# A change to a kernel

A Trainium2 kernel in Tile. Each change is traced through the code before it is run; then its result is given, and at the end why.

## The inputs

From the reference program:

~~~python
kernel_name = 'mk_conv_seq_d2_conv_nchw1024_94f0dd'
~~~

The reference program's inputs, by name, type and shape:

~~~text
x: float32 [4, 1024, 32, 32]
L0_conv_w_qkv: float32 [3072, 1024]
L0_conv_b_qkv: float32 [3072]
L0_conv_q_norm_w: float32 [1024]
L0_conv_k_norm_w: float32 [1024]
L0_conv_w_proj: float32 [1024, 1024]
L0_conv_norm_out_w: float32 [1024]
L1_conv_w1: float32 [256, 1024, 1, 1]
L1_conv_b1: float32 [256]
L1_conv_g1: float32 [256]
L1_conv_be1: float32 [256]
L1_conv_w2: float32 [256, 256, 3, 3]
L1_conv_b2: float32 [256]
L1_conv_g2: float32 [256]
L1_conv_be2: float32 [256]
L1_conv_w3: float32 [1024, 256, 1, 1]
L1_conv_b3: float32 [1024]
L1_conv_g3: float32 [1024]
L1_conv_be3: float32 [1024]
L1_conv_residual_scale: float32 [1]
~~~

## The kernel

This version passes the check below. Parts that the changes do not touch are left out, as marked.

~~~python
from collections import deque
from contextlib import ExitStack
import numpy as np
import concourse.bass as bass
import concourse.tile as tile
from concourse import mybir
from concourse.masks import make_identity
from concourse._compat import with_exitstack
F32 = mybir.dt.float32
AF = mybir.ActivationFunctionType
ALU = mybir.AluOpType
AX = mybir.AxisListType
PSUM = bass.MemoryType.PSUM
DRAM = bass.MemoryType.DRAM
P = 128
B, C, H, W = 4, 1024, 32, 32
N = H * W
NT = C // P
HD = 64
NHP = C // (2 * HD)
CH = 512
NCH = N // CH
FB = P
NFB = C // FB
PL = 256
NPT = PL // P
EPS_RMS = 1e-6
EPS_BN = 1e-5
WQ, WK, WV, WP, W1 = 0, NFB, 2 * NFB, 3 * NFB, 4 * NFB
# ... lines 30 to 34 left out
COL = {}
_at = 0
for _name, _n in _COLS:
    COL[_name] = _at
    _at += _n
NVEC = _at
SWAP = [i ^ 1 for i in range(32)]
NH = NT // 2
NG = NT // 2
QH = P // 4
SUMS = ("S2", "S1", "S3", "S4")
OUTER = ("A11", "A12", "S2", "S3", "S1", "S4", "A22")
TARGET = ("22", "11", "12", "21", "22", "12", "21")
QT = CH // 2
DEN_MIN, DEN_MAX = 1e-9, 1e15
@with_exitstack
def layers_kernel(ctx, tc, x, wblk, w2, w3, vecs, cos, sin, out):
    nc = tc.nc
    flag = ctx.enter_context(tc.tile_pool(name="flag", bufs=1))
    bad = flag.tile([1, 1], mybir.dt.int32, name="bad")
    program(tc, x, wblk, w2, w3, vecs, cos, sin, out, bad)
    shifted = nc.values_load(bad[0:1, 0:1], min_val=0, max_val=P)
    with tc.If(shifted > 0):
        program(tc, x, wblk, w2, w3, vecs, cos, sin, out, None)
@with_exitstack
def program(ctx, tc, x, wblk, w2, w3, vecs, cos, sin, out, bad):
    nc = tc.nc
    u = "f" if bad is not None else "s"
    ctx.enter_context(tc.manual_schedule(engines={mybir.EngineType.PE}))
    const = ctx.enter_context(tc.tile_pool(name=f"const{u}", bufs=1))
    dram = ctx.enter_context(tc.tile_pool(name=f"dram{u}", bufs=1, space=DRAM))
    x1d = dram.tile([NT, P, B * N], F32, name=f"x1d{u}")
    h1d = dram.tile([NPT, P, B * N], F32, name=f"h1d{u}")
    ones = const.tile([P, P], F32, name="ones")
    nc.vector.memset(ones, 1.0)
    eps_rms = const.tile([P, 1], F32, name="eps_rms")
    nc.vector.memset(eps_rms, EPS_RMS)
    eps_q = const.tile([P, 1], F32, name="eps_q")
    nc.vector.memset(eps_q, HD * EPS_RMS)
    eps_bn = const.tile([P, 1], F32, name="eps_bn")
    nc.vector.memset(eps_bn, EPS_BN)
    vec = const.tile([P, NVEC], F32, name="vec")
    nc.gpsimd.dma_start(vec, vecs)
    def col(name, i=0):
        return vec[:, COL[name] + i : COL[name] + i + 1]
    wqk = const.tile([P, NT], F32, name="wqk")
    nc.vector.tensor_tensor(
        wqk, vec[:, COL["qw"] : COL["qw"] + NT], vec[:, COL["kw"] : COL["kw"] + NT], ALU.mult
    )
    alpha = const.tile([P, 1], F32, name="alpha")
    sp = [const.tile([P, 1], F32, name=f"sp{i}") for i in range(5)]
    nc.vector.tensor_scalar(sp[0], col("rs"), -1.0, None, ALU.mult)
    nc.vector.tensor_tensor(sp[0], sp[0], col("rs"), ALU.min)
    nc.scalar.activation(sp[1], sp[0], AF.Exp)
    nc.vector.tensor_scalar(sp[2], sp[1], 1.0, None, ALU.add)
    nc.scalar.activation(sp[3], sp[2], AF.Ln)
    nc.vector.tensor_scalar(sp[2], sp[2], -1.0, None, ALU.add)
    nc.vector.tensor_scalar(sp[4], sp[2], 0.0, None, ALU.is_equal)
    nc.vector.tensor_tensor(sp[2], sp[2], sp[4], ALU.add)
    nc.vector.tensor_tensor(sp[3], sp[3], sp[4], ALU.add)
    nc.vector.reciprocal(sp[2], sp[2])
    nc.vector.tensor_tensor(sp[3], sp[3], sp[2], ALU.mult)
    nc.vector.tensor_tensor(sp[3], sp[3], sp[1], ALU.mult)
    nc.vector.tensor_scalar(alpha, col("rs"), 0.0, None, ALU.max)
    nc.vector.tensor_tensor(alpha, alpha, sp[3], ALU.add)
# ... lines 100 to 106 stand in the diff
    with tc.tile_pool(name=f"st{u}", bufs=2) as st, ExitStack() as s:
        tp = s.enter_context(tc.tile_pool(name=f"tp{u}", bufs=1))
        kp = s.enter_context(tc.tile_pool(name=f"kp{u}", bufs=1))
        wring = s.enter_context(tc.tile_pool(name=f"wring{u}", bufs=8))
        tmp = s.enter_context(tc.tile_pool(name=f"tmp{u}", bufs=4))
        big = s.enter_context(tc.tile_pool(name=f"big{u}", bufs=3))
        acc = s.enter_context(tc.tile_pool(name=f"acc{u}", bufs=2))
        inner = s.enter_context(ExitStack())
        kv = inner.enter_context(tc.tile_pool(name=f"kv{u}", bufs=1))
        xp = inner.enter_context(tc.tile_pool(name=f"xp{u}", bufs=1))
        cosT = tp.tile([P, N], F32, tag="cos", name="cosT")
        sinT = tp.tile([P, N], F32, tag="sin", name="sinT")
        ident = None
        if bad is None:
# ... lines 121 to 123 left out
        half = [slice(c * CH, (c + 1) * CH) for c in range(NCH)]
        psum = {}
        open_pools = ExitStack()
        def psum_for(stage):
            open_pools.close()
            psum.clear()
            sizes = {
                "proj": [("o1", [P, CH], 4), ("o2", [P, CH], 4)],
                "att": [("sc", [P, 2, CH], 3), ("cx", [P, CH], 1), ("dn", [P, CH], 1)],
            }[stage]
            for name, shape, bufs in sizes:
                pool = open_pools.enter_context(
                    tc.tile_pool(name=f"{name}{u}{nc.next_id()}", bufs=bufs, space=PSUM, reuse_waits="tile")
# ... lines 137 to 141 left out
        def temp(name):
            return tmp.tile([P, CH], F32, tag="tmp", name=name)
        def big_temp(name):
            return big.tile([P, N], F32, tag="big", name=name)
        def load_x(b, c, rows=range(NT)):
            for i in rows:
                nc.sync.dma_start(xs[b][:, i, half[c]], x[b, i * P : (i + 1) * P, half[c]])
        def chunk(name):
            return wring.tile([P, NH, P], F32, tag="w", name=name)
        def flat(t):
            return t.rearrange("p a b -> p (a b)")
# ... lines 153 to 156 left out
        def operands(b, base, g, name):
            at = base // NT * NG + g
# ... lines 159 to 163 left out
            a11, a12 = (block(base, g, ih, f"{name}_1{ih}") for ih in range(2))
            a21, a22 = (block(base, g + NG, ih, f"{name}_2{ih}") for ih in range(2))
            s1 = chunk(f"w_{name}_s1")
            nc.vector.tensor_tensor(s1, a21, a22, ALU.add)
            nc.vector.tensor_tensor(a21, a11, a21, ALU.subtract)
            nc.vector.tensor_tensor(a11, s1, a11, ALU.subtract)
            nc.vector.tensor_tensor(a12, a12, a11, ALU.subtract)
            spend(4 * TT)
            for o, t in enumerate((a11, s1, a21, a12)):
                nc.gpsimd.dma_start(wd[at, o], flat(t))
            return [a11, s1, a21, a12, a22]
        TT = 0.21
        later, waiting = [], deque()
        pace = {"at": 0, "room": 0.0}
        def spend(cost):
            pace["room"] -= cost
        def after(n, step):
            later.append((pace["at"] + n, step))
        def product_done(share=1.0):
            pace["at"] += share
            pace["room"] = min(pace["room"] + share, 1.2)
            due = [s for at, s in later if at <= pace["at"]]
            later[:] = [(at, s) for at, s in later if at > pace["at"]]
            for step in due:
                step()
            while waiting and pace["room"] > 0:
                next_waiting()
        def next_waiting():
            cost, step = waiting.popleft()
            spend(cost)
            step()
        def rest(leave=0):
            while later or len(waiting) > leave:
                product_done()
        def sums(ts, bs, i):
            at, low = slice(i, i + 2), slice(i + NH, i + NH + 2)
            b11, b12, b21, b22 = (bs[:, r, h] for r in (at, low) for h in half)
            t1, t2, t4 = (t[:, at, :] for t in ts)
            nc.vector.tensor_tensor(t1, b12, b11, ALU.subtract)
            nc.vector.tensor_tensor(t2, b22, t1, ALU.subtract)
            nc.vector.tensor_tensor(b12, b22, b12, ALU.subtract)
            nc.vector.tensor_tensor(t4, b21, t2, ALU.subtract)
        def queue_sums(ts, bs):
            for i in range(0, NH, 2):
                waiting.append((7 * TT, lambda i=i: sums(ts, bs, i)))
        def project(b, base, bs, ts, outs, bias, squares, tokens, tag, w1=None):
            right = {
                "A11": lambda i: bs[:, i, half[0]], "A12": lambda i: bs[:, i + NH, half[0]],
                "S2": lambda i: ts[1][:, i, :], "S1": lambda i: ts[0][:, i, :],
                "S3": lambda i: bs[:, i, half[1]], "S4": lambda i: bs[:, i + NH, half[1]],
                "A22": lambda i: ts[2][:, i, :],
            }
            def product(o, w, name, first, last):
                r = right[name]
                if not tokens:
                    for i in range(NH):
                        nc.tensor.matmul(
                            o, w[:, i, :], r(i), start=first and i == 0, stop=last and i == NH - 1,
# ... lines 222 to 224 left out
                for t in range(CH // P):
                    at = slice(t * P, (t + 1) * P)
# ... lines 227 to 233 left out
            def take(out, o, c):
                if bias is None or c is None:
                    nc.scalar.copy(out, shaped(o))
                else:
                    nc.scalar.activation(out, o, AF.Identity, bias=col(bias, c))
            def add(out, o, c):
                spend(TT)
                if bias is None:
                    nc.vector.tensor_tensor(out, shaped(o), out, ALU.add)
                else:
                    nc.vector.scalar_tensor_tensor(out, o, col(bias, c), out, ALU.add, ALU.add)
            def add_sbuf(out, t):
                spend(TT)
                nc.vector.tensor_tensor(out, shaped(t), out, ALU.add)
            if w1 is None:
                w1 = [block(base, g, ih, f"{tag}_{b}_{g}_{ih}") for ih in range(2) for g in range(NG)]
            w2, mine = {}, {}
            for g in range(NG):
                o = mine[g] = bank("o1", f"pa_{tag}_{b}_{g}")
                product(o, w1[g], "A11", True, False)
                take(outs(g)[0], o, None)
                product_done()
            for g in range(NG):
                c11 = outs(g)[0]
# ... lines 258 to 264 stand in the diff
            for g in range(NG):
                n = f"{tag}_{b}_{g}"
                _, c12, c21, c22 = outs(g)
                o, w = mine[g], w2[g]
                product(o, w[0], "S2", False, False)
                take(c12, o, None)
                product_done()
                o2 = bank("o2", f"pc_{n}")
                product(o2, w[1], "S1", True, False)
                p5 = temp(f"p5_{n}")
                nc.scalar.activation(p5, o2, AF.Identity, bias=col(bias, g + NG)) if bias else nc.scalar.copy(p5, o2)
                product_done()
                if g + 1 < NG:
                    w2[g + 1] = operands(b, base, g + 1, f"{tag}_{b}_{g + 1}b")
                product(o, w[2], "S3", False, False)
                take(c22, o, None)
                after(1, lambda c22=c22, p5=p5: add_sbuf(c22, p5))
                after(3, lambda c22=c22: squares(c22, 1))
                product_done()
                product(o2, w[3], "S4", False, True)
                after(1, lambda c12=c12, o2=o2, g=g: add(c12, o2, g))
                after(2, lambda c12=c12: squares(c12, 1))
                product_done()
                product(o, w[4], "A22", False, True)
                take(c21, o, g + NG)
                squares(c21, 0)
                product_done()
        def quarters(of, ob, tb, oq, tq, tokens=False):
# ... lines 293 to 331 stand in the diff
                    for i in range(2):
                        at = dict(start=first and q == 0 and i == 0, stop=last and q == 1 and i == 1)
                        if tokens:
                            nc.tensor.matmul(
                                o[:, q].rearrange("p (g f) -> p g f", g=2), r[:, i, q * P : (q + 1) * P],
                                wt[:, :, i, :], skip_group_check=True, **at,
                            )
                        else:
                            nc.tensor.matmul(o[:, q], wt[:, q, i, :], r[:, i, :], skip_group_check=True, **at)
            def b_(k, iq, tq):
                return right(k, iq, tq)
            def inner(k, part):
                t1, t2, t3, t4 = t_[k] = room(k)
                spend(2 * TT)
                if part == 0:
                    nc.vector.tensor_tensor(t1, b_(k, 0, 1), b_(k, 0, 0), ALU.subtract)
                    nc.vector.tensor_tensor(t2, b_(k, 1, 1), t1, ALU.subtract)
                else:
                    nc.vector.tensor_tensor(t3, b_(k, 1, 1), b_(k, 0, 1), ALU.subtract)
                    nc.vector.tensor_tensor(t4, b_(k, 1, 0), t2, ALU.subtract)
            def bank2(kind, name):
                return bank(kind, name).rearrange("p (q e) -> p q e", q=2)
            def target(k, oq, tq):
                ob, tb = (int(i) - 1 for i in TARGET[k])
# ... lines 356 to 358 left out
            def add(out, a, b):
# ... lines 360 to 367 left out
            def whole(c, h):
                ob, tb = (int(i) - 1 for i in c)
# ... lines 370 to 398 left out
            for k in range(len(OUTER)):
# ... lines 400 to 404 left out
                ob = banks_[k][2] = bank2("o2", f"p5_{n}_{k}")
# ... lines 406 to 414 left out
                after(2 * H2, lambda k=k, p5=p5: add_to(k, 1, 1, p5))
# ... lines 416 to 419 left out
                mm(ob, w[k][5], b_(k, 1, 1), False, True)
                after(2 * H2, lambda k=k, ob=ob: add_to(k, 0, 1, ob))
                product_done(H2)
                mm(o, w[k][6], t_[k][3], False, True)
                if k > 4:
                    after(2 * H2, lambda k=k, o=o: add(target(k, 1, 0), target(k, 1, 0), o))
                else:
                    nc.scalar.copy(part(k, 1, 0), o)
                after(2 * H2, lambda k=k: outer_done(k))
                product_done(H2)
        def qk_proj(b, base, bs, ts, bias, dst, tag, w1=None, two=None):
            total = acc.tile([P, N], F32, tag="tot", name=f"sq{tag}_{b}")
# ... lines 432 to 438 stand in the diff
                    nc.scalar.activation(total[:, half[c]], at, AF.Square, bias=bias)
# ... lines 440 to 448 stand in the diff
                after(0.5, more)
            if two is None:
                project(b, base, bs, ts, outs, bias, squares, False, tag, w1)
                return total
            def ready(c):
                ob, tb = (int(i) - 1 for i in c)
                for i in range(NG):
# ... lines 456 to 469 stand in the diff
                return [
                    v[:, c * n : (c + 1) * n, f * P : (f + 1) * P] for f in (g, g + NG) for c in range(NCH)
                ]
            project(b, WV, bs, ts, outs, None, lambda *a, **k: None, True, "v")
            return v
        def operand(bs, ts):
            def right(k, iq, tq):
                name = OUTER[k]
                at = slice(2 * iq, 2 * iq + 2), slice(tq * QT, (tq + 1) * QT)
                if name in ("S2", "S1", "A22"):
                    return ts[{"S1": 0, "S2": 1, "A22": 2}[name]][:, at[0], at[1]]
                rb, tb = {"A11": (0, 0), "A12": (1, 0), "S3": (0, 1), "S4": (1, 1)}[name]
                return quarters(bs, rb, tb, iq, tq)
            return right
        def in_place(bs, ts, dest, tokens):
            right = operand(bs, ts)
            def room(k):
                e = [
                    quarters(dest, 1, 0, i, j, tokens) if k < 2 else right(0, i, j)
                    for i in range(2) for j in range(2)
                ]
                if k < 2:
                    e[3 - k] = quarters(dest, 0, 1, 1, 1 - k, tokens)
                    return e[0], e[1], e[2], e[3]
                return e[0], e[1], right(k, 0, 1), e[2 + k % 2]
            def spare(k, oq, tq):
                return right(1, k % 2, 1) if (oq, tq) == (0, 1) else right(1, oq, 0)
            return right, room, spare
        def beside(bs, ts, units):
            def room(k):
                return units[12], units[13], units[14], units[15 if k % 2 == 0 else 0]
# ... lines 501 to 507 stand in the diff
                    nc.tensor.matmul(o, ones, total[:, half[c]], start=True, stop=True)
                    nc.scalar.activation(total[:, half[c]], o, AF.Sqrt, bias=eps, scale=scale)
                after(1, invert)
            def invert():
# ... lines 512 to 518 stand in the diff
                nc.vector.tensor_tensor(rc, cosT, total, ALU.mult)
                nc.vector.tensor_tensor(total, sinT, total, ALU.mult)
            def swap(f):
                sw = swapped[f] = big_temp(f"{tag}s_{b}_{f}")
                for i in range(2):
                    nc.gpsimd.dma_start(sw[i::2, :], dst[1 - i :: 2, f, :])
            def turn(f):
                if f + 2 < NT:
                    swap(f + 2)
                k, sw = dst[:, f, :], swapped.pop(f)
                for t, table, bias in ((k, rc, col("bq", f)), (sw, total, bq_swapped[:, f : f + 1])):
                    if w is not None:
                        nc.vector.scalar_tensor_tensor(t, t, w[:, f : f + 1], table, ALU.mult, ALU.mult)
                    elif biased:
                        nc.vector.tensor_tensor(t, t, table, ALU.mult)
                    else:
                        nc.vector.scalar_tensor_tensor(t, t, bias, table, ALU.add, ALU.mult)
                nc.vector.tensor_tensor(k, k, sw, ALU.add)
            def then(c):
                if c == 0:
                    for f in range(2):
                        swap(f)
                    return
                waiting.append((4 * TT, tables))
                for f in range(NT):
                    waiting.append((6 * TT, lambda f=f: turn(f)))
            inverse_rms(total, eps, scale, f"{tag}_{b}", then)
        def shifts(q_all, k_all, n, hp, c):
            rows = []
            for j in range(2):
                d = slice(j * HD, (j + 1) * HD)
                row = temp(f"row_{n}_{j}")[0:1, :]
                for t in range(CH // P):
                    sc = bank("sc", f"sm_{n}_{j}_{t}")
                    q = q_all[d, hp, c * CH + t * P : c * CH + (t + 1) * P]
                    for kh in range(N // CH):
                        nc.tensor.matmul(sc[:, kh], q, k_all[d, hp, half[kh]], start=True, stop=True)
                    m = acc.tile([P, 1], F32, tag="m", name=f"m_{n}_{j}_{t}")
                    nc.vector.tensor_reduce(m, sc.rearrange("p a k -> p (a k)"), AX.X, ALU.max, negate=True)
                    o = bank("dn", f"mt_{n}_{j}_{t}")
                    nc.tensor.matmul(o[0:1, :P], m, ident, start=True, stop=True)
                    nc.vector.tensor_copy(row[:, t * P : (t + 1) * P], o[0:1, :P])
                rows.append(row)
            return rows
        def mean_of_v(q_all, c, hp, w):
# ... lines 564 to 577 stand in the diff
                    p = probs_[:, t]
                    sc = bank("sc", f"sc_{n}_{t}")
                    for j in range(2):
                        d = slice(j * HD, (j + 1) * HD)
                        nc.tensor.matmul(
                            sc[:, j], k_all[d, hp, t * P : (t + 1) * P], q_all[d, hp, at],
                            start=True, stop=bad is not None,
                        )
                    if bad is None:
                        for j in range(2):
                            nc.tensor.matmul(sc[:, j], ones[0:1, :], rows[j], start=False, stop=True)
                    nc.scalar.activation(p, sc, AF.Exp)
                    if t == 1:
                        nc.vector.tensor_tensor(d_, probs[0], p, ALU.add)
                    elif t > 1:
                        nc.vector.tensor_tensor(d_, d_, p, ALU.add)
                    probs.append(p)
                o = bank("cx", f"cx_{n}")
                for t in range(N // P):
                    for j in range(2):
                        h0 = (2 * hp + j) * HD
                        nc.tensor.matmul(
                            o[j * HD : (j + 1) * HD, :], v[:, t, h0 : h0 + HD], probs[t][:, j],
# ... lines 601 to 611 stand in the diff
                for i, d_ in enumerate(sums_):
# ... lines 613 to 630 stand in the diff
                nc.vector.scalar_tensor_tensor(y, y, col("ow", f), total[:, at], ALU.mult, ALU.mult)
                nc.gpsimd.dma_start(y, x[b, f * P : (f + 1) * P, at], accum_op=ALU.add)
                nc.gpsimd.dma_start(x1d[f, :, b * N + at.start : b * N + at.stop], y)
            def then(c):
                if last:
# ... lines 636 to 642 stand in the diff
            o = bank("o2", f"c1_{b}_{c}_{f}")
            for i in range(NT):
                ih, ii = divmod(i, NH)
                nc.tensor.matmul(
                    o, w[f][ih][:, ii, :], ys[:, i, half[c]], start=(i == 0), stop=(i == NT - 1)
                )
                if i == NH - 1:
                    product_done()
            h = temp(f"h1_{b}_{c}_{f}")
            nc.scalar.activation(h, o, AF.Identity, bias=col("b1", f))
            def stats():
                nc.vector.bn_stats(h1stats[:, f, b * NCH + c, :], h)
                nc.sync.dma_start(h1d[f, :, b * N + c * CH : b * N + (c + 1) * CH], h)
                if then is not None:
                    then()
            after(1, stats)
            product_done()
        def norm_of(stats, g, be, name):
# ... lines 661 to 663 left out
            nc.scalar.activation(sc, mv[:, 1:2], AF.Sqrt, bias=eps_bn)
            nc.vector.reciprocal(sc, sc)
# ... lines 666 to 671 left out
        def queue_filters():
            raw = t_tiles("w2")
            taps = w2.rearrange("p (c k f) -> p c k f", c=NPT, k=9)
            for dy in range(3):
                for dx, slot in enumerate((0, 1, 3)):
                    nc.sync.dma_start(
                        raw[dy][:, slot, :].rearrange("p (c f) -> p c f", c=NPT), taps[:, :, 3 * dy + dx, :]
                    )
            two = [tp.tile([P, 2, CH], F32, tag=n, name=f"u2_{n}") for n in ("cos", "sin")]
            def sums_of(g0, g1, g2, new):
                nc.vector.tensor_tensor(new, g0, g2, ALU.add)
                nc.scalar.mul(g1, g1, 0.5)
                nc.vector.scalar_tensor_tensor(g1, new, 0.5, g1, ALU.mult, ALU.add)
                nc.vector.tensor_tensor(new, new, g1, ALU.subtract)
            for dy in range(3):
                r = raw[dy]
                waiting.append((3 * TT, lambda r=r: sums_of(r[:, 0], r[:, 1], r[:, 3], r[:, 2])))
            for h in range(2):
                js = slice(2 * h, 2 * h + 2)
                waiting.append(
                    (6 * TT, lambda h=h, js=js: sums_of(*(raw[dy][:, js] for dy in range(3)), two[h]))
                )
# ... lines 694 to 701 stand in the diff
        def t_tiles(b):
            return [tp.tile([P, NH, CH], F32, tag=f"T{i}", name=f"t{i}_{b}") for i in range(3)]
        def v_room(name):
            return kv.tile([P, N // P, C], F32, tag="v", name=name)
        vector_and_act = {mybir.EngineType.DVE, mybir.EngineType.Activation}
        regions = ExitStack()
        regions.enter_context(tc.manual_schedule(engines=vector_and_act))
        psum_for("proj")
        xs = {0: x_tile(0)}
        ts = {0: t_tiles(0)}
        w1 = [block(WQ, 0, 0, "q_0_0_0")]
        load_x(0, 0, range(NH))
        w1 += [block(WQ, g, 0, f"q_0_{g}_0") for g in range(1, NG)]
        load_x(0, 0, range(NH, NT))
        w1 += [block(WQ, g, 1, f"q_0_{g}_1") for g in range(NG)]
        load_x(0, 1)
        nc.sync.dma_start(cosT, cos)
        nc.sync.dma_start(sinT, sin)
        queue_sums(ts[0], xs[0])
        room = v_room("rq_0")
        for b in range(B):
            units = [flat(room[:, i // 2 : i // 2 + 1, :])[:, half[i % 2]] for i in range(16)]
            units = [t.rearrange("p (q e) -> p q e", q=2) for t in units]
            q_all = kv.tile([P, NT, N], F32, tag="q", name=f"q_{b}")
            two = (0, *beside(xs[b], ts[b], units)) if b > 0 else None
            tq = qk_proj(b, WQ, xs[b], ts[b], "bq", q_all, "q", w1 if b == 0 else None, two)
            rope(b, q_all, tq, eps_q, HD / C, None, "q", flat(room[:, 2:3, :]), b == 0)
            if b == 1:
                w = conv1_weights(b)
                for c in range(NCH):
                    for f in range(NPT):
                        conv1(b - 1, f, c, w, yt[b - 1])
            k_all = kp.tile([P, NT, N], F32, tag="k", name=f"k_{b}")
            tk = qk_proj(b, WK, xs[b], ts[b], "bk", k_all, "k")
            rk = acc.tile([P, N], F32, tag="tot", name=f"rk_{b}")
# ... lines 737 to 783 stand in the diff
            o_norm(b, ty, yt[b], b == B - 1)
        back[B - 2] = kv.tile([P, NT, N], F32, tag="q", name="back")
        read_back(B - 2)
        w = conv1_weights("last")
        for b in (B - 3, B - 2):
            for c in range(NCH):
                for f in range(NPT):
                    conv1(b, f, c, w, back[b])
        rest()
        if bad is not None:
            dt = temp("dens")
            nc.sync.dma_start(dt, dens)
            lim = [const.tile([P, 1], F32, name=f"lim{i}") for i in range(2)]
# ... lines 797 to 800 left out
            nc.vector.tensor_tensor(lim[0], lim[0], lim[1], ALU.mult)
        inner.close()
        vp = s.enter_context(tc.tile_pool(name=f"vp{u}", bufs=1, reuse_waits="tile"))
        hx = s.enter_context(tc.tile_pool(name=f"hx{u}", bufs=3, reuse_waits="tile"))
# ... lines 805 to 814 left out
        def fill(b, i):
            nc.scalar.activation(
                pad[i][:, 1 : H + 1, 1 : W + 1], h1[b, i].rearrange("p (a c) -> p a c", a=H), AF.Relu,
                bias=n1[i][1], scale=n1[i][0],
# ... lines 819 to 862 left out
        for f in range(NPT):
            for c in range(NCH):
                then = (first_channels, other_channels)[f] if c == NCH - 1 else None
# ... lines 866 to 868 left out
        ps = s.enter_context(tc.tile_pool(name=f"ps2{u}", bufs=8, space=PSUM, reuse_waits="tile"))
# ... lines 870 to 890 left out
            n = nq[h] = acc.tile([P, 2, CH], F32, tag="tot", name=f"n_{b}_{f}_{h}")
# ... lines 892 to 935 left out
        for b in range(B):
# ... lines 937 to 963 left out
            if b == 0:
                for k in range(NPT):
                    for g in range(NT // NH):
                        src = w3.rearrange("p (k f) -> p k f", k=NPT)
# ... lines 968 to 989 left out
            stats = st.tile([P, B * NCH, nc.vector.BN_STATS_DIM], F32, tag="s3", name=f"s3_{f}")
# ... lines 991 to 1017 left out
def _rope_tables():
# ... lines 1019 to 1031 left out
    pair = (np.arange(P) % HD) // 2
    sign = np.where(np.arange(P) % 2 == 0, -1.0, 1.0).astype(np.float32)
    cos = np.cos(ang).astype(np.float32).T[pair]
    sin = np.sin(ang).astype(np.float32).T[pair] * sign[:, None]
# ... lines 1036 to 1039 left out
def kernel(**inputs):
# ... lines 1041 to 1047 left out
    bias = l0["b_qkv"].reshape(3, C)
# ... lines 1049 to 1054 left out
    cos, sin = _rope_tables()
# ... lines 1056 to 1068 left out
    for name, v in given.items():
        v = np.ascontiguousarray(v)
        arrays[f"in_{name}_dram"] = v
        args.append(nc.dram_tensor(f"in_{name}_dram", v.shape, mybir.dt.from_np(v.dtype), kind="ExternalInput").ap())
    args.append(nc.dram_tensor("out_0_dram", (B, C, N), F32, kind="ExternalOutput").ap())
# ... lines 1074 to 1077 left out
~~~

## The check

Each version is built for the chip and then run in the instruction-level simulator with its race detector on. The run must end, and the outputs must be finite and agree with the reference within bounds. A version can fail by a data race, a semaphore race, a deadlock, NaN or inf, wrong values, a read of memory that it has not written, or a refusal by the build. The simulator fills memory that was never written with NaN and refuses most reads of bytes that still belong to an earlier tile. Tile gives a tile its slot at its first write; tiles of one tag take their slots in the order in which the code first writes them, while other ready work may be reordered; a deadlock over slots is found when the kernel is built.

## Change 1, to the kernel above

~~~diff
--- before.py
+++ after.py
@@ -100,7 +100,7 @@
     h2stats = const.tile([P, NPT, B * NCH, nc.vector.BN_STATS_DIM], F32, name="h2stats")
     h1stats = const.tile([P, NPT, B * NCH, nc.vector.BN_STATS_DIM], F32, name="h1stats")
     wd = dram.tile([4 * NG, len(SUMS), P, NH * P], F32, name=f"wd{u}")
-    wd2 = dram.tile([3, len(OUTER), 7, P, CH], F32, name=f"wd2{u}")
+    wd2 = dram.tile([3, len(OUTER), len(SUMS), P, CH], F32, name=f"wd2{u}")
     dens = dram.tile([P, CH], F32, name=f"dens{u}")
     bq_swapped = const.tile([P, NT], F32, name="bq_swapped")
     nc.vector.stream_shuffle(bq_swapped, vec[:, COL["bq"] : COL["bq"] + NT], SWAP)
@@ -258,7 +258,7 @@
                 o2 = bank("o2", f"pb_{tag}_{b}_{g}")
                 product(o2, w1[NG + g], "A12", True, True)
                 after(1, lambda o2=o2, c11=c11, g=g: add(c11, o2, g))
-                after(2, lambda c11=c11: squares(c11, 0, early=True))
+                after(2, lambda c11=c11: squares(c11, 0))
                 product_done()
                 if g == 1:
                     w2[0] = operands(b, base, 0, f"{tag}_{b}_0b")
@@ -293,39 +293,41 @@
             if tokens:
                 return of[:, 4 * tb + 2 * tq : 4 * tb + 2 * tq + 2, ob * CH + oq * QT : ob * CH + (oq + 1) * QT]
             return of[:, 4 * ob + 2 * oq : 4 * ob + 2 * oq + 2, tb * CH + tq * QT : tb * CH + (tq + 1) * QT]
-        def prepare(which, base, k, g, alloc):
+        def quarter(t, base, k, oq, iq):
             ob, ih = {"A11": (0, 0), "A12": (0, 1), "A22": (1, 1)}.get(OUTER[k], (None, None))
-            pair = alloc(f"pre_{which}_{k}_{g}")
-            for i, t in enumerate(pair):
-                gg = g + 2 * i
-                if ob is None:
-                    nc.sync.dma_start(t, wd[base // NT * NG + gg, SUMS.index(OUTER[k])])
-                else:
-                    nc.sync.dma_start(t, wblk[base + ob * NG + gg][:, ih * CH : (ih + 1) * CH])
+            if ob is None:
+                at = base // NT * NG + 2 * oq
+                src = wd[at : at + 2, SUMS.index(OUTER[k]), :, iq * QT : (iq + 1) * QT]
+            else:
+                at = base + ob * NG + 2 * oq
+                src = wblk[at : at + 2][:, :, ih * CH + iq * QT : ih * CH + (iq + 1) * QT]
+            nc.sync.dma_start(t.rearrange("p (g f) -> p g f", g=2), src.rearrange("g p f -> p g f"))
+        def prepare(which, base, k, alloc):
+            a11, a12, a21, a22 = a = alloc(f"pre_{which}_{k}")
+            for i, t in enumerate(a):
+                quarter(t, base, k, i // 2, i % 2)
             def make():
-                new = alloc(f"new_{which}_{k}_{g}")
-                s2, s1, s3, s4 = (n[:, h * QT : (h + 1) * QT] for n in new for h in range(2))
-                a11, a12, a21, a22 = (a[:, h * QT : (h + 1) * QT] for a in pair for h in range(2))
-                nc.vector.tensor_tensor(s1, a21, a22, ALU.add)
-                nc.vector.tensor_tensor(s2, s1, a11, ALU.subtract)
-                nc.vector.tensor_tensor(s3, a11, a21, ALU.subtract)
-                nc.vector.tensor_tensor(s4, a12, s2, ALU.subtract)
-                at = slice(g * QT, (g + 1) * QT)
-                for m, a in enumerate((a11, a12, s2, s1, s3, s4, a22)):
-                    nc.sync.dma_start(wd2[which, k, m][:, at], a)
+                nc.vector.tensor_tensor(a22, a21, a22, ALU.add)
+                nc.vector.tensor_tensor(a21, a11, a21, ALU.subtract)
+                nc.vector.tensor_tensor(a11, a22, a11, ALU.subtract)
+                nc.vector.tensor_tensor(a12, a12, a11, ALU.subtract)
+                for m, t in enumerate((a11, a22, a21, a12)):
+                    nc.gpsimd.dma_start(wd2[which, k, m], t)
             return make
         def pieces(name):
-            return [flat(chunk(f"w_{name}_{i}")) for i in range(2)]
+            return [flat(chunk(f"w_{name}_{i}")) for i in range(4)]
         def big_pieces(name):
-            t = big_temp(name)
-            return [t[:, h] for h in half]
-        def project2(b, which, right, room, spare, dest, tokens, tag, ready):
+            return [t[:, h] for t in (big_temp(f"{name}_{i}") for i in range(2)) for h in half]
+        def project2(b, which, base, right, room, spare, dest, tokens, tag, ready):
             n, H2 = f"{tag}_{b}", 0.5
             w, banks_, t_ = {}, {}, {}
             def weights(k):
                 w[k] = [chunk(f"w_{n}_{k}_{m}") for m in range(7)]
-                for m in range(7):
-                    nc.sync.dma_start(flat(w[k][m]), wd2[which, k, m])
+                for m, t in enumerate(w[k]):
+                    if m in (0, 1, 6):
+                        quarter(flat(t), base, k, m // 6, m and 1)
+                    else:
+                        nc.sync.dma_start(flat(t), wd2[which, k, m - 2])
             def mm(o, wt, r, first, last):
                 wt = flat(wt).rearrange("p (g i f) -> p g i f", g=2, i=2)
                 for q in range(2):
@@ -432,7 +434,7 @@
             seen = set()
             def outs(g):
                 return [dst[:, f, h] for f in (g, g + NG) for h in half]
-            def squares(at, c, early=False, bias=None):
+            def squares(at, c, bias=None):
                 bias = 0.0 if bias is None else bias
                 if c not in seen:
                     seen.add(c)
@@ -440,9 +442,6 @@
                     return
                 sq = temp(f"sq_{tag}_{b}")
                 nc.scalar.activation(sq, at, AF.Square, bias=bias)
-                if early:
-                    nc.gpsimd.dma_start(total[:, half[c]], sq, accum_op=ALU.add)
-                    return
                 def more():
                     spend(TT)
                     nc.vector.tensor_tensor(total[:, half[c]], total[:, half[c]], sq, ALU.add)
@@ -456,14 +455,14 @@
                     f = ob * NG + i
                     after(
                         0.5 * (i // 2 + 1),
-                        lambda f=f: squares(dst[:, f, half[tb]], tb, c == "11", col(bias, f) if bias else None),
+                        lambda f=f: squares(dst[:, f, half[tb]], tb, col(bias, f) if bias else None),
                     )
-            project2(b, two[0], two[1], two[2], two[3], dst, False, tag, ready)
+            project2(b, two[0], base, two[1], two[2], two[3], dst, False, tag, ready)
             return total
         def v_proj(b, bs, ts, two=None):
             v = kv.tile([P, N // P, C], F32, tag="v", name=f"v_{b}")
             if two is not None:
-                project2(b, 1, two(v)[0], two(v)[1], two(v)[2], v, True, "v", lambda c: None)
+                project2(b, 1, WV, two(v)[0], two(v)[1], two(v)[2], v, True, "v", lambda c: None)
                 return v
             def outs(g):
                 n = N // P // 2
@@ -501,7 +500,7 @@
             def spare(k, oq, tq):
                 return units[1 + k % 2] if (oq, tq) == (0, 1) else units[3 + oq]
             return operand(bs, ts), room, spare
-        def inverse_rms(total, eps, scale, name, then):
+        def inverse_rms(total, eps, scale, name, then, lag=4):
             def root():
                 for c in range(NCH):
                     o = bank("o2", f"ss_{name}_{c}")
@@ -512,7 +511,7 @@
                 for c in range(NCH):
                     waiting.append((5 * TT, lambda c=c: nc.vector.reciprocal(total[:, half[c]], total[:, half[c]])))
                     then(c)
-            after(4, root)
+            after(lag, root)
         def rope(b, dst, total, eps, scale, w, tag, rc, biased=True):
             swapped = {}
             def tables():
@@ -564,14 +563,14 @@
             cx = q_all[:, hp, half[c]]
             nc.vector.tensor_tensor(cx, cx, w, ALU.mult)
             nc.gpsimd.tensor_scalar(cx, cx, col("bv", hp), None, ALU.add)
-        def attention(b, c, q_all, k_all, v, probs_, ready, extra):
+        def attention(b, c, q_all, k_all, v, probs_, late, ready, extra):
             at = half[c]
             sums_ = []
             for hp in range(NHP):
                 n = f"{b}_{c}_{hp}"
-                if waiting:
-                    next_waiting()
                 rows = shifts(q_all, k_all, n, hp, c) if bad is None else None
+                if late:
+                    late.pop(0)()
                 probs = []
                 d_ = acc.tile([P, 2, CH], F32, tag="tot", name=f"den_{n}")
                 for t in range(N // P):
@@ -601,11 +600,15 @@
                             start=(t == 0), stop=(t == N // P - 1),
                         )
                 nc.scalar.copy(q_all[:, hp, at], o)
-                if extra:
+                sums_.append(d_)
+                if hp % 2 == 1:
+                    for r in ready:
+                        mean_of_v(q_all, *r)
+                    ready.clear()
+                if waiting:
+                    next_waiting()
+                elif extra:
                     extra.pop(0)()
-                sums_.append(d_)
-                if ready:
-                    mean_of_v(q_all, *ready.pop(0))
                 if hp % 2 == 0:
                     continue
                 dn = bank("dn", f"dn_{n}")
@@ -613,18 +616,20 @@
                     for j in range(2):
                         q = slice((2 * i + j) * QH, (2 * i + j + 1) * QH)
                         nc.tensor.matmul(dn[q, :], ones[:, :QH], d_[:, j], start=True, stop=True)
-                r = temp(f"rec_{n}")
-                nc.vector.reciprocal(r, dn)
-                k = 2 * ((b * NCH + c) * NHP + hp - 1)
-                if bad is not None:
-                    nc.sync.dma_start(dens[k : k + 4, :], r[::QH, :])
-                w = big_temp(f"inv_{n}")
-                for i in range(2):
-                    for j in range(4):
-                        q = slice((2 * i + j // 2) * QH, (2 * i + j // 2 + 1) * QH)
-                        nc.sync.dma_start(w[j * QH : (j + 1) * QH, half[i]], r[q, :])
-                    ready.append((c, hp - 1 + i, w[:, half[i]]))
                 sums_ = []
+                late.append(lambda *a, n=n, hp=hp, dn=dn: inverses(b, c, hp, n, dn, ready))
+        def inverses(b, c, hp, n, dn, ready):
+            r = temp(f"rec_{n}")
+            nc.vector.reciprocal(r, dn)
+            k = 2 * ((b * NCH + c) * NHP + hp - 1)
+            if bad is not None:
+                nc.sync.dma_start(dens[k : k + 4, :], r[::QH, :])
+            w = big_temp(f"inv_{n}")
+            for i in range(2):
+                for j in range(4):
+                    q = slice((2 * i + j // 2) * QH, (2 * i + j // 2 + 1) * QH)
+                    nc.sync.dma_start(w[j * QH : (j + 1) * QH, half[i]], r[q, :])
+                ready.append((c, hp - 1 + i, w[:, half[i]]))
         def o_norm(b, total, ys, last):
             def norm(f, at):
                 y = ys[:, f, at]
@@ -636,7 +641,7 @@
                     waiting.extend([(TT, lambda f=f: norm(f, half[c])) for f in range(NT)])
                 elif c == 1:
                     waiting.extend([(2 * TT, lambda f=f: norm(f, slice(0, N))) for f in range(NT)])
-            inverse_rms(total, eps_rms, 1.0 / C, f"y_{b}", then)
+            inverse_rms(total, eps_rms, 1.0 / C, f"y_{b}", then, 5 if last else 4)
         def conv1_weights(name):
             return [[block(W1, f, ih, f"c1_{name}_{f}_{ih}") for ih in range(2)] for f in range(NPT)]
         def conv1(b, f, c, w, ys, then=None):
@@ -694,8 +699,8 @@
             for i in range(4):
                 for j in range(4):
                     uw[i, j] = two[j // 2][:, j % 2] if i == 2 else raw[(0, 1, None, 2)[i]][:, j]
-        def read_back(b):
-            for i in range(NT):
+        def read_back(b, rows=range(NT)):
+            for i in rows:
                 nc.sync.dma_start(back[b][:, i, :], x1d[i, :, b * N : (b + 1) * N])
         def x_tile(b):
             return xp.tile([P, NT, N], F32, tag="x", name=f"x_{b}")
@@ -737,47 +742,57 @@
             rope(b, k_all, tk, eps_rms, 1.0 / C, wqk, "k", rk)
             v = v_proj(b, xs[b], ts[b], (lambda v, b=b: in_place(xs[b], ts[b], v, True)) if b > 0 else None)
             rest(leave=4)
-            regions.close()
             psum_for("att")
-            extra = []
+            todo = []
             if b < 2:
                 which, base = ((0, WQ), (2, WP))[b]
-                def prepare_all(k, g, which=which, base=base):
-                    prepare(which, base, k, g, pieces)()
-                extra = [lambda k=k, g=g: prepare_all(k, g) for k in range(len(OUTER)) for g in range(2)]
-            ready = []
+                todo = [(which, base, k) for k in range(len(OUTER))]
+            if b == 0:
+                todo += [(1, WV, k) for k in range(3)]
+            made = []
+            def extra_step():
+                if made:
+                    made.pop()()
+                if todo:
+                    made.append(prepare(*todo.pop(0), pieces))
+            extra = [extra_step] * (len(todo) + 1) if todo else []
+            late, ready = [], []
             probs_ = xp.tile([P, N // P, 2, CH], F32, tag="x", name=f"p_{b}")
             for c in range(NCH):
-                attention(b, c, q_all, k_all, v, probs_, ready, extra)
-            for r in ready:
-                mean_of_v(q_all, *r)
+                attention(b, c, q_all, k_all, v, probs_, late, ready, extra)
             psum_for("proj")
-            regions.enter_context(tc.manual_schedule(engines=vector_and_act))
             room = v_room(f"to_{b}")
             tc_ = [
                 room[:, 2 * i : 2 * i + 2, :].rearrange("p a (c t) -> p (a c) t", c=NCH) for i in range(3)
             ]
-            if b > 0:
-                for i in range(0, NH, 2):
-                    after(1 + i, lambda i=i: sums(tc_, q_all, i))
-            else:
-                queue_sums(tc_, q_all)
+            def means(q_all=q_all, ready=ready):
+                for r in ready:
+                    mean_of_v(q_all, *r)
+            after(0.1, late.pop(0))
+            after(1, lambda q=q_all, t=tc_: sums(t, q, 0))
+            after(3, means)
+            after(4, lambda q=q_all, t=tc_: sums(t, q, 2))
             if b + 1 < B:
                 xs[b + 1] = x_tile(b + 1)
                 ts[b + 1] = t_tiles(b + 1)
-                for c in range(NCH):
-                    load_x(b + 1, c)
-                queue_sums(ts[b + 1], xs[b + 1])
+                rows = (0, 1, 4, 5, 2, 3, 6, 7)
+                for j in range(NT):
+                    def load(b=b, i=rows[j]):
+                        for c in range(NCH):
+                            load_x(b + 1, c, (i,))
+                    after(3 + 1.5 * j, load)
+                for i in range(0, NH, 2):
+                    def queue(b=b, i=i):
+                        waiting.append((7 * TT, lambda: sums(ts[b + 1], xs[b + 1], i)))
+                    after(3 + 1.5 * (2 * i + 3) + 2, queue)
                 if b == 0:
-                    for k in range(len(OUTER)):
-                        for g in range(2):
-                            def step(k=k, g=g):
-                                after(2, prepare(1, WV, k, g, big_pieces))
-                            waiting.append((5 * TT, step))
+                    for k in range(3, len(OUTER)):
+                        after(5 * (k - 3) + 0.5, lambda k=k: after(4, prepare(1, WV, k, big_pieces)))
             else:
-                queue_filters()
                 back = {B - 3: x_tile(b + 1)}
-                read_back(B - 3)
+                after(3, queue_filters)
+                for i in range(NT):
+                    after(8 + 1.5 * i, lambda i=i: read_back(B - 3, (i,)))
             yt[b] = kp.tile([P, NT, N], F32, tag="k", name=f"y_{b}")
             two = (2, *in_place(q_all, tc_, yt[b], False)) if b > 0 else None
             ty = qk_proj(b, WP, q_all, tc_, None, yt[b], "y", None, two)
~~~

### Trace

1. Hunks in order.
- `wd2` shrinks to `[3, 7, 4, P, CH]`.
- `squares` loses `early`; the gpsimd accumulate DMA into `total` goes.
- New `quarter`. `prepare` takes four pieces and works in place. `pieces` gives 4 chunks (tag "w", 8 slots), `big_pieces` two "big" tiles (3 slots).
- `project2` gains `base`; `weights` reads m = 0, 1, 6 by `quarter`, the rest from `wd2[which, k, m - 2]`.
- `inverse_rms` gains `lag` (5 for the last batch).
- `attention`: the reciprocal block moves to `inverses`, deferred through `late`. It touches bank "dn" (1 slot) and tags "tmp" and "big".
- `read_back` takes rows.
- Main loop: `regions.close()` and its re-entry are removed; `todo`/`extra_step` are new; `means`, `sums`, `load`, `queue`, `prepare`, `queue_filters` and `read_back` are deferred by `after`.

2. Does `quarter` give the old layout? Before, `wd2[which,k,m][:, g*QT:(g+1)*QT]` held, for g = 0, 1: a11 = block g, columns 0:256; a12 = block g, 256:512; a21 and a22 the same from block g+2. Now `quarter(t, base, k, oq, iq)` reads blocks `2*oq, 2*oq+1`, columns `iq*QT`, and writes `p (g f)` with g = 2. With i = 0..3, (oq, iq) = (0,0), (0,1), (1,0), (1,1). Source `[P, 2, 256]` matches the destination. The layouts agree.

3. In-place sums. a22 becomes a21+a22 = s1; a21 becomes a11−a21 = s3; a11 becomes s1−a11 = s2; a12 becomes a12−s2 = s4. Stored order (a11, a22, a21, a12) is (s2, s1, s3, s4), old m = 2..5. In `weights`, m = 0 gives (0,0). m = 1 gives `1 // 6 = 0`, `1 and 1 = 1`, so a12. m = 6 gives (1,1), raw a22. `m - 2` spans 0..3, inside `len(SUMS) = 4`.

4. Who writes `wd` and `wd2` before the reads? `wd` for WQ and WV is written by `operands` in batch 0 before attention 0. `wd` for WP is written in the output projection of batch 0, before `which = 2` is prepared in attention 1. In batch 0 `todo` has 7+3 = 10 items and `extra` 11 steps. Attention has 2×8 = 16 trips; `rest(leave=4)` leaves at most 4 for `waiting`, so 12 remain for 11. Batch 1 needs 8. For k = 3..6 of WV, `prepare` runs at 0.5, 5.5, 10.5, 15.5 and `make` at about 5, 10, 15, 20, inside the 28 products of the plain projection. All are written in time.

5. Slot counts. In `extra_step`, `made.pop()()` finishes four chunks before four new ones are loaded: at most 8 of 8. The last step only makes. `big_pieces` holds 2 "big" tiles from `prepare` to `make`, and each `make` (at 5) precedes the next `prepare` (at 6). The third slot serves `inv` from the last `inverses`, freed by `means` at 3. Leftover swap tiles, two live, plus one `inv` also make 3. No excess.

6. `late` within attention. `late.append` runs at odd hp; `late.pop(0)()` runs at the top of the next trip, before the next `bank("dn", f"dn_{n}")`. `ready` is filled at an even hp and consumed at the following odd hp. At c = 1, hp = 0 the entry for (c = 0, hp = 7) pops. Only (1, 7) is left for `after(0.1, late.pop(0))`; its lambda binds n, hp, dn by default and b, c from its own call. `d_` (2 slots): hp = 2 waits on the dn matmuls of hp = 1, already issued. In the fallback, `shifts` at an even hp asks `bank("dn", "mt...")` before `late.pop(0)()` releases the single slot. This is examined in step 8.

7. The last `inverses` runs after `psum_for("proj")` has closed the pool of `dn`. `nc.vector.reciprocal(r, dn)` is traced after the first product of the output projection. "o1" and "o2" take 4+4 banks, all 8, so one of them covers the bank of `dn` (the last, bank 7, by allocation order an "o2" slot). The first product writes an "o1" bank. If the reuse waits were fixed at pool close, this late read would be unguarded, or the builder could refuse a read of a tile from a closed pool. Releases depend on all accessors and scheduling happens at context exit, which suggests the read is included; lines 137 to 141 are left out. In `project`, the first "o2" write comes after four products, later than the reciprocal. Open but not certain.

8. The fallback order. With `bad is None`, at hp = 2:
`rows = shifts(q_all, k_all, n, hp, c) if bad is None else None` comes first, then `if late: late.pop(0)()`.
The tile `dn_{n}` of hp = 1 was written by matmuls and its only reader is `nc.vector.reciprocal(r, dn)` in `inverses`. In `shifts`, `o = bank("dn", f"mt_{n}_{j}_{t}")` is written by `nc.tensor.matmul(o[0:1, :P], m, ident, ...)` and needs the one slot of `("dn", [P, CH], 1)`. That matmul waits for the reciprocal. The matmul's input `m` comes from `tensor_reduce` on DVE, and `tensor_copy(row, o[0:1, :P])` on DVE reads its result.

9. Is DVE free to run the reciprocal early? Before the change, `regions.close()` ended the manual schedule for DVE and ACT before attention. Now the region `tc.manual_schedule(engines=vector_and_act)` stays open throughout, so DVE keeps written order: `tensor_reduce(m)`, `tensor_copy(row...)`, and only after all eight of those pairs `reciprocal(r, dn)`. The Trainium skill, PSUM — Partial Sum Buffer, states that the VectorE queue is strict FIFO. The cycle: `tensor_copy` waits on the mt matmul; the matmul waits on the dn slot; the slot waits on the reciprocal; the reciprocal stands behind `tensor_copy`. How `bank` tags its tiles is in the omitted lines, but the pool has one buffer and the "att" pools already fill 6+1+1 = 8 banks, so a second dn slot cannot exist. The fallback is traced inside `tc.If(shifted > 0)` and built whether or not it runs, so the cycle appears at build.

10. Remaining places. `sums(t, q, 0)` at 1 reads rows 0, 1, 4, 5 of `q_all`; the pending means touch hp = 6, 7, done at 3, before `sums(t, q, 2)` at 4. The product at g = 0 of A11 reads rows 0..3 only. `queue` for i = 0 fires at 9.5 after loads j ≤ 3 (7.5); i = 2 at 15.5 after j = 7 (13.5). These close.

11. Weighing. Values and indices hold. The late read of `dn` in step 7 is a possible refusal or race. The slot cycle of steps 8 and 9 holds on every schedule given fixed DVE order, first at b = 0, c = 0, hp = 2 of the fallback. The forecast is a deadlock found when the kernel is built.

Verdict before the run: it deadlocks (chance of passing: 14 in 100).

### Result

The version deadlocked.

~~~text
DeadlockException: Deadlock detected!
Tile w_pre_2_2_0_4919 (needed by I-4923, InstDMACopy from kernel.py::304) is waiting for a slot of tag 'w' of pool 'wringf' (bufs=8); all of that tag's slots are held by w_pre_2_0_0_4750, w_pre_2_0_1_4751, w_pre_2_0_2_4752, w_pre_2_0_3_4753, w_pre_2_1_0_4841, w_pre_2_1_1_4842, w_pre_2_1_2_4843, w_pre_2_1_3_4844.
Tile x_2_5701 (needed by I-5796, InstDMACopy from kernel.py::148) is waiting for a slot of tag 'x' of pool 'xpf' (bufs=1); all of that tag's slots are held by p_1_4484.
Tile den_1_0_0_4485 (needed by I-4494, InstTensorTensor from kernel.py::590) is waiting for a slot of tag 'tot' of pool 'accf' (bufs=2); all of that tag's slots are held by rk_1_3998, sqk_1_3703.
Tile sc_1_0_1_3_4564 (needed by I-4565, InstMatmult from kernel.py::581) is waiting for a slot of tag 'sc' of pool 'scf4472' (bufs=3); all of that tag's slots are held by sc_1_0_1_0_4550, sc_1_0_1_1_4554, sc_1_0_1_2_4559.
If the tiles on a line above must be live at the same time, raise bufs= for their tag or give some of them another tag.
  line 1089, in kernel: with tile.TileContext(nc) as tc:
~~~

## Trying a fix

The third line of the message is the root: `den_1_0_0` waits for a "tot" slot, and `rk_1` and `sqk_1` hold both. `rest(leave=4)` may leave four key `turn` steps, the last readers of those tiles. In `attention` `next_waiting()` now follows the hp = 0 adds into `d_`. Because the change removed `regions.close()`, VectorE keeps that order, so the add blocks the turns that would free its slot. The hp = 1 "sc" tiles, the "w" pieces and `x_2` wait behind it. A repair must drain the turns before attention; moving `next_waiting()` up would run only one before `den_1_0_0`. The same slip stands in the fallback: `shifts` needs the "dn" slot before `inverses` reads `dn`, as steps 8 and 9 found, so that call moves ahead.

~~~diff
--- before.py
+++ after.py
@@ -569,7 +569,7 @@
             for hp in range(NHP):
                 n = f"{b}_{c}_{hp}"
-                rows = shifts(q_all, k_all, n, hp, c) if bad is None else None
                 if late:
                     late.pop(0)()
+                rows = shifts(q_all, k_all, n, hp, c) if bad is None else None
                 probs = []
                 d_ = acc.tile([P, 2, CH], F32, tag="tot", name=f"den_{n}")
@@ -742,5 +742,5 @@
             rope(b, k_all, tk, eps_rms, 1.0 / C, wqk, "k", rk)
             v = v_proj(b, xs[b], ts[b], (lambda v, b=b: in_place(xs[b], ts[b], v, True)) if b > 0 else None)
-            rest(leave=4)
+            rest()
             psum_for("att")
             todo = []
~~~

Both "tot" tiles of the keys have their last reads before the first `d_`, and each `dn` is read before the next "dn" tile in either pass. Eleven extra steps fit in sixteen trips; one reciprocal tile and two rows fit in four "tmp" slots. The risks left are the last `dn`, read after its pool closes, and the later `sums` at 4, whose order against left-out lines of `project2` cannot be checked. Passing is more likely than not. Chance of passing: 69 in 100.

The patched version passed the check.

The run confirms that the two edits together pass the check; the patched version was not run on a chip. The patch cures the fault. The word "must" before the patch is too strong: what is needed is that the last reads of `rk_1` and `sqk_1` do not stand behind the add that needs their slot, and draining is one way to get that. The patch gives up the placing of up to four leftover key turns among the trips of attention, and leaves `if waiting:` in `attention` with nothing to run. The "dn" move was not tested alone, so neither that cycle nor the need for its edit is proven by a run.

## Why change 1 failed

The rule comes from the code and the message: a slot is freed after a tile's last reader, so on an engine kept in written order that reader must not be written behind the write that needs the slot, nor behind work that waits on that write. The original kernel also has `rest(leave=4)`; there `regions.close()` let VectorE's leftover turns be ordered ahead of the blocked add.

On a chip. The build stops while the instructions are being ordered, so no program exists and nothing reaches a chip.

The trace in hindsight. The deadlock was forecast from a different cycle. Step 9 decided it and rightly saw that VectorE now keeps written order, but applied that only to "dn". Step 11 rests its forecast on that cycle, "first at b = 0, c = 0, hp = 2 of the fallback"; the reported deadlock is in the first program, at b = 1, c = 0, hp = 0. Step 6 counted only `d_` tiles in "tot" and missed the two tables of the keys, though step 4 noted the leftover steps. Step 5's "No excess" covers "w" and "big" but not "tot", the tag that ran out. The "dn" cycle of steps 8 and 9 was never run alone; the patched version removes it by calling `late.pop(0)()` before `shifts`. Step 7's late read of `dn` after its pool closes is untouched by the patch, and the patched version passed with it. Steps 7 and 9 rested in part on left-out lines.

To carry over. When a change extends a manual schedule over a region or moves where deferred steps are traced, list every tile of each shared tag still live on entry. Where its last reader runs on an engine kept in written order, check that the reader is not written behind the write that needs its slot, nor behind work on that engine that waits on that write.
